# A change to a kernel

A Trainium2 kernel in raw Bass. Each change is traced through the code before it is run; then its result is given, and at the end why.

## The inputs

From the reference program:

~~~python
kernel_name = 'mk_early_fusion_d1_tok_img2048_r4_1f2298'
~~~

The reference program's inputs, by name, type and shape:

~~~text
x: float32 [8, 256, 64, 2]
txt: float32 [8, 128, 512]
L0_tok_log_dt: float32 [256]
L0_tok_log_w_real: float32 [256, 64]
L0_tok_w_imag: float32 [256, 64]
L0_attn_W_to_kv: float32 [128, 512]
L0_attn_W_compress: float32 [64, 128]
L0_attn_ln_gamma: float32 [64]
L0_attn_ln_beta: float32 [64]
L0_attn_W_q_comp: float32 [64, 64]
L0_attn_W_kv_comp: float32 [128, 64]
L0_attn_W_comp2lat: float32 [128, 64]
L0_attn_W_out_res: float32 [512, 128]
L0_attn_b_out_res: float32 [512]
L0_ffn_gate_weight: float32 [8, 512]
L0_ffn_gate_w: float32 [8, 352, 512]
L0_ffn_up_w: float32 [8, 352, 512]
L0_ffn_down_w: float32 [8, 512, 352]
L0_ffn_sh_gate_w: float32 [704, 512]
L0_ffn_sh_up_w: float32 [704, 512]
L0_ffn_sh_down_w: float32 [512, 704]
~~~

## The kernel

This version passes the check below. Parts that the changes do not touch are left out, as marked.

~~~python
from contextlib import ExitStack
import concourse.bass as bass
import numpy as np
from concourse import mybir
F32 = mybir.dt.float32
I32 = mybir.dt.int32
U32 = mybir.dt.uint32
F16 = mybir.dt.float16
ALU = mybir.AluOpType
ACT = mybir.ActivationFunctionType
AX = mybir.AxisListType
P = 128
B, H, N, D = 8, 256, 64, 512
TXT = 128
S = H + TXT
TB = S // P
NT = B * TB
ROWS = B * S
DC = 64
E, EG = 8, 4
F = 352
KC = D // P
FCH = [0, P, F - P]
BLK = 2 * KC * F + len(FCH) * D
NSH = 2
NB = NSH + E
SLOT_TILES = (2 * ROWS + E * (P - 1)) // P
# ... lines 28 to 32 left out
SCALE = DC**-0.5
# ... lines 34 to 38 left out
X_SCALE = 2.0**11
W_SCALE = 2.0**8
# ... lines 41 to 46 left out
GCH, UCH = 6, 5
# ... lines 48 to 53 left out
GATE_UNITS, UP_UNITS, HALF_M = (0, 2, 4, 5, 7, 9), (1, 3, 4, 6, 8, 10), 2
# ... lines 55 to 59 left out
class Steps:
    def __init__(self, sem, names, looped=False):
        self.sem, self.names, self.looped, self.done = sem, list(names), looped, 0
        assert len(set(self.names)) == len(self.names)
    def at(self, name, i=0):
        n = self.names.index(name) + 1
        if not self.looped:
            return n
        return (i + 1) * len(self.names) + n
    def last(self, i=0):
# ... lines 70 to 76 left out
def columns(items):
    cols, at = {}, 0
    for name, width in items:
        cols[name] = (at, at + width)
        at += width
    return cols, at
# ... lines 83 to 89 stand in the diff
    ("k_rot", P), ("v", P), ("gamma", 1), ("beta", 1), ("bias", D),
])
SIN_PI = 3.1415925
LIM = 0.5 - 2e-7
C1 = 6.28125
C2 = round((TWO_PI - C1) * 2**21) / 2**21
# ... lines 96 to 103 left out
def early_table():
    real = (np.arange(P) < HALF)[:, None]
    return fill(EARLY, NEARLY, {"phase": np.where(real, 0.0, -0.25), "half_pi": np.pi / 2, "half_pi_low": SIN_PI / 2})
def rope_table():
    dim = np.arange(0, DC, 2, dtype=np.float32) / np.float32(DC)
    inv = np.float32(1.0) / np.power(np.float32(10000.0), dim, dtype=np.float32)
    ang = (np.arange(S, dtype=np.float32)[:, None] * inv[None, :]).astype(np.float64)
    cos, sin = np.cos(ang).T, np.sin(ang).T
    p = np.arange(P)[:, None]
    return fill(ROPE, NROPE, {
        "cos": np.concatenate([cos] * 4), "sin": np.concatenate([-sin, sin, -sin, sin]),
        "mask": np.where(np.arange(P)[None, :] > p, NEG, 0.0),
    })
def late_table():
    p = np.arange(P)[:, None]
# ... lines 119 to 125 stand in the diff
    pad = np.zeros((P, SLOT_TILES, 2), np.uint32)
    pad[:, :, 0] = ROWS + np.arange(P)[:, None]
    return pad.reshape(P, -1)
def build(nc, a):
    with ExitStack() as ctx:
        def sb(name, shape, dt=F32):
            return ctx.enter_context(nc.sbuf_tensor(name, shape, dt))
        def sem(name):
            return ctx.enter_context(nc.semaphore(name))
        def steps(name, names, looped=False):
            return Steps(sem(name), names, looped)
# ... lines 137 to 140 left out
        gate_T = sb("gate_T", [P, KC * E])
        PS = ctx.enter_context(nc.psum_tensor("PS", [P, 8, 512], F32))
# ... lines 143 to 151 left out
        def lc(name):
            return late[:, LATE[name][0]:LATE[name][1]]
        ident = lc("ident")
        XT1_AT = NB * BLK - 3 * D
        HT0 = XT1_AT - NT * D
        htok = cut(big, HT0, NT, D)
# ... lines 158 to 167 left out
        MAG_B, CR, CI = cut(big, 0, Q), cut(big, 3 * Q, Q), cut(big, R2 + 9 * Q, Q)
        MAG_ZW = PS.rearrange("p b x -> p (b x)")
# ... lines 170 to 214 left out
        BASE, RHOB = cut(work, 12 * H, 3 * H), cut(work, 16 * H, 3 * H)
        DT, EW, WI, S_, KS, TH, SH, CH, RZ, RW, RHO, R, X1, X2 = (
            SA[0], SA[1], SA[2], SA[3], SA[4], SA[5], SA[6], SA[7], BASE[:, 0:H], BASE[:, H:2 * H], RHOB[:, 2 * H:3 * H], BASE[:, 2 * H:3 * H], SA[8], SA[9])
# ... lines 218 to 241 left out
        def tok_scalar(act):
            act.wait_ge(set_v.sem, set_v.at("xf2"))
            act.activation(XTH, XF, ACT.Tanh, scale=0.5).then_inc(set_a.now("xt"), 1)
            act.wait_ge(set_v.sem, set_v.at("rho"))
            act.activation(TH, RHO, ACT.Tanh, scale=0.5).then_inc(set_a.now("th"), 1)
            act.wait_ge(set_v.sem, set_v.at("rho64"))
            for j in range(AW):
                last = act.activation(by_8(MAG_ZW)[:, :, j], RHOB[:, 0:2 * H], ACT.Exp, scale=float(j))
            last.then_inc(set_a.now("mag_zw"), 1)
            act.wait_ge(set_v.sem, set_v.at("r2"))
            act.wait_ge(s_early, 16)
            act.activation(SH, R, ACT.Sin, scale=SIN_PI).then_inc(set_a.now("sh"), 1)
            act.activation(CH, R, ACT.Sin, scale=SIN_PI, bias=ec("half_pi_low")).then_inc(set_a.now("ch"), 1)
            act.wait_ge(set_v.sem, set_v.at("fw"))
            for g in GROUPS:
                for j in range(AW):
                    out = by_8(TURN[:, g * Q:(g + 1) * Q])[:, :, j]
                    if g == 2:
                        last = act.activation(out, R, ACT.Identity, scale=float(j), bias=ec("phase"))
                    else:
                        last = act.activation(out, (RZ, RW)[g], ACT.Copy, scale=float(j))
                last.then_inc(set_a.now(f"t{g}"), 1)
            for g in GROUPS:
                part = slice(g * Q, (g + 1) * Q)
                act.wait_ge(set_v.sem, set_v.at(f"gt{g}"))
                act.activation(SIN[:, part], KT[:, part], ACT.Sin, scale=(2 if g == 2 else -2) * SIN_PI).then_inc(set_a.now(f"sin{g}"), 1)
                act.activation(TURN[:, part], KT[:, part], ACT.Abs).then_inc(set_a.now(f"abs{g}"), 1)
                act.wait_ge(set_a.sem, set_a.at(f"abs{g}"))
                act.activation(COS[:, part], TURN[:, part], ACT.Sin, scale=-2 * SIN_PI, bias=ec("half_pi")).then_inc(set_a.now(f"cos{g}"), 1)
            for j in range(AW):
                last = act.activation(by_8(MAG_B)[:, :, j], RHO, ACT.Exp, scale=float(j))
            last.then_inc(set_a.now("mag_b"), 1)
            act.wait_ge(s_par, 16)
            act.wait_ge(set_g.sem, set_g.at("wsum"))
            for x, part, mean in (("kv", pc("to_kv"), ec("centre_kv")), ("c", pc("compress_T"), ec("centre_c"))):
                act.activation(part, part, ACT.Copy, accum_out=mean).then_inc(wb_a.now(x + "_sum"), 1)
                act.wait_ge(wb_a.sem, wb_a.at(x + "_sum"))
                act.activation(mean, mean, ACT.Copy, scale=-1.0 / (D if x == "kv" else DC)).then_inc(wb_a.now(x + "_mean"), 1)
# ... lines 280 to 353 left out
        def tok_vector(dve):
            v = nc.vector
            def own():
                dve.wait_ge(set_v.sem, set_v.last())
# ... lines 358 to 376 left out
            v.tensor_scalar(XTH.bitcast(I32), XK, 127.0, 2.0**23, ALU.add, ALU.mult).then_inc(set_v.now("xbits"), 1)
# ... lines 378 to 422 left out
            v.tensor_tensor(X2, TH, X2, ALU.subtract).then_inc(set_v.now("t2"), 1)
            own()
            v.tensor_tensor(X2, X2, X1, ALU.subtract).then_inc(set_v.now("er"), 1)
            v.scalar_tensor_tensor(X3, SH, 2.0, CH, ALU.mult, ALU.mult).then_inc(set_v.now("t3"), 1)
# ... lines 427 to 429 left out
            v.tensor_tensor(X1, X3, WI, ALU.mult).then_inc(set_v.now("p1"), 1)
# ... lines 431 to 515 left out
        def turn_y(pe, k):
# ... lines 517 to 519 left out
            for x in range(4):
                mm = pe.transpose(PS[:, 4 + k % 4, x * P:(x + 1) * P], Y[:, 4 * k + x, :], ident)
# ... lines 522 to 533 left out
        CN = alloc(PAIRS, 3, 2 * DC)
        KROT, TQ, TK, VS, OT = alloc(S), alloc(S), alloc(S), alloc(3, P), alloc(S)
        CSQ = alloc(2 * 6, DC)
        WO = alloc(D)
# ... lines 538 to 542 left out
        XS = [cut(big, (3 + k) * D, D).bitcast(F16) for k in range(3)]
        P_AT = [0, P, 3 * P]
        T_AT = [0, 3 * P, 5 * P]
        WEIGHTS16 = big[:].bitcast(F16)
# ... lines 547 to 550 left out
            return cut(work, at, *dims)
        ST, MV, RS, VT, CVAR, CRS = small(NT, 6), small(NT, 2), small(NT), small(NT), small(NT), small(NT)
        NMAX, NMS, SUM, RSUM = small(2, 3), small(2, 3), small(2, 3), small(2, 3)
        NORM, NB_MAX, KSC, OSC = small(MCH), small(6), small(1), small(1)
        LOG = small(NT, E)
        R3 = lambda: small(NT, E)
# ... lines 557 to 562 stand in the diff
        NTILE, TINCL, BASE = small(E), small(E), small(E)
        SL, SLT, PAY = small(2, NT), small(2, NT), small(2 * NT, 2)
        IDX = SLT.bitcast(U32)
        ident16 = small(P // 2).bitcast(F16)
        EXPT, EOFF = small(SLOT_TILES), small(SLOT_TILES).bitcast(I32)
        SLOTS = small(SLOT_TILES, 2)
        G_NUM = [small(2).bitcast(U32) for _ in range(4)]
        S_NUM = [small(2).bitcast(U32) for _ in range(2)]
        GATE16 = small(KC * E).bitcast(F16)
# ... lines 572 to 577 left out
        AC = [small(F).bitcast(F16) for _ in range(2)]
        XT = [small(D) for _ in range(2)]
        SG = [small(F) for _ in range(2)]
        AT = [small(3 * P).bitcast(F16) for _ in range(2)]
        YO = [small(D) for _ in range(2)]
        assert st_at[0] <= WORK
        EXPC = cut(work, sc_at, SLOT_TILES, E)
# ... lines 585 to 587 left out
        X16, XT16 = [x.bitcast(F16) for x in X], [x.bitcast(F16) for x in XT]
        def x_turned(tile, at):
            return tile[:, at:at + 3 * D].bitcast(F16).rearrange("p (t k x) -> p t k x", t=3, k=2 * KC)
# ... lines 591 to 594 left out
        A_HIGH, A_LOW = (cut(work, ro_at + 3 * D + k * GCH * S // 2, GCH * S // 2).bitcast(F16).rearrange("p (m x) -> p m x", m=GCH) for k in range(2))
# ... lines 596 to 605 left out
        x2_d, slots_d, out_d = a["x2"], a["slots"], a["out"]
        s_zero, s_padz, s_pad, s_gate16, s_id16 = (sem(n) for n in ("s_zero", "s_padz", "s_pad", "s_gate16", "s_id16"))
# ... lines 608 to 635 left out
        lg_x, lg_high, lg_low, lg_logit, lg_read = (sem(f"lg_{n}") for n in ("x", "high", "low", "logit", "read"))
        ff_p, ff_silu, ff_mul, ff_hi, ff_lo, ff_add = (sem(f"ff_{n}") for n in ("p", "silu", "mul", "hi", "lo", "add"))
# ... lines 638 to 661 left out
        def out_weights(pe):
            pe.wait_ge(set_g.sem, set_g.at("wsum"))
            pe.wait_ge(tr_a.sem, tr_a.at(f"bank{2 * B - 1}"))
            pe.matmul(PS[:, 7, :], pc("lat_2"), pc("out_res_T"), start=True, stop=True).then_inc(cm_p.now("wo"), 1)
# ... lines 666 to 668 left out
        def copy_compressed(act, p):
            act.wait_ge(cm_p.sem, cm_p.at(f"c{p}"))
            for half in range(2):
                bank = PS[:, C_BANK[p] + half, 0:3 * DC]
                act.activation(CN[:, p, half, :], bank[:, 0:2 * DC], ACT.Copy)
                last = act.activation(CN[:, p, 2, half * DC:(half + 1) * DC], bank[:, 2 * DC:3 * DC], ACT.Copy)
            last.then_inc(cm_a.now(f"cn{p}"), 1)
# ... lines 676 to 683 left out
        def own_ln():
            nc.vector.wait_ge(ln_v.sem, ln_v.last())
# ... lines 686 to 701 left out
        def cn_groups(p0, p1):
            return CN[:, p0:p1].rearrange("p q k (b d) -> p (q k b) d", d=DC)
        def squares(dve, g, p0, p1):
            v, at = nc.vector, slice(p0 * 6, p1 * 6)
            cn, sq = cn_groups(p0, p1), CSQ[:, 0:6 * (p1 - p0), :]
            dve.wait_ge(cm_a.sem, cm_a.at(f"cn{p1 - 1}"))
# ... lines 708 to 711 left out
            for p in range(p0, p1):
# ... lines 713 to 715 left out
        def scale_c(dve, g, p0, p1):
            at = slice(p0 * 6, p1 * 6)
            dve.wait_ge(ln_g.sem, ln_g.at(f"crs_{g}"))
            cn = cn_groups(p0, p1)
            nc.vector.tensor_tensor(cn, cn, CRS[:, at].unsqueeze(2).broadcast_to([P, (p1 - p0) * 6, DC]), ALU.mult).then_inc(
# ... lines 721 to 733 left out
        def c_scale(pool, g, p0, p1):
            at = slice(p0 * 6, p1 * 6)
            pool.wait_ge(ln_v.sem, ln_v.at(f"vc{p1 - 1}"))
            pool.tensor_tensor(CRS[:, at], CVAR[:, at], lc("minus_half")[:, at], ALU.pow).then_inc(ln_g.now(f"crs_{g}"), 1)
# ... lines 738 to 741 left out
        def gpsimd_prologue(pool):
            pool.wait_ge(tr_p.sem, tr_p.at("bank0"))
            pool.wait_ge(s_late, 16)
            pool.tensor_copy(ident16, ident).then_inc(s_id16, 1)
            pool.wait_ge(s_gate, 16)
            high, low = GATE16[:, 0:KC * E], GATE16[:, KC * E:2 * KC * E]
            pool.tensor_tensor(gate_T[:], gate_T[:], lc("w_scale").broadcast_to([P, KC * E]), ALU.mult).then_inc(s_gate16, 1)
            pool.wait_ge(s_gate16, 1)
            pool.tensor_copy(high, gate_T[:]).then_inc(s_gate16, 1)
            pool.wait_ge(s_gate16, 2)
            pool.tensor_tensor(low, gate_T[:], high, ALU.subtract).then_inc(s_gate16, 1)
            pool.memset(WO, 0.0).then_inc(s_zero, 1)
            pool.wait_ge(s_zero, 1)
            pool.dma_start(x2_d[ROWS:ROWS + P, :], WO.bitcast(F16)).then_inc(s_padz, 16)
            pool.dma_start(out_d[ROWS:ROWS + P, :], WO).then_inc(s_padz, 16)
            pool.dma_start(slots_d.rearrange("(p t) c -> p (t c)", p=P), a["pad"]).then_inc(s_slots0, 16)
            c_scale(pool, 0, 0, 1)
            bias(pool, 0)
            pool.wait_ge(s_padz, 32)
            pool.sem_inc(s_pad, 1)
        LATE_PIECES = [(block, k) for block in (1, 6, 4, 5, 7) for k in range(PIECES)]
        LATE_PIECES += [(8, k) for k in range(3)] + [(0, k) for k in range(PIECES)] + [(8, k) for k in range(3, PIECES)]
        LAST_FROM = LATE_PIECES.index((0, 0))
        SPLITS = SHARED_PIECES + len(LATE_PIECES)
        LATE_COUNT = [0] * (B * SH_UNITS)
        for n in range(43, B * SH_UNITS):
            u = UNITS[n][1]
            if n < 86:
                count_here = 0 if u in UP_UNITS else 2 if u >= MCH else 1
                LATE_COUNT[n] = min(count_here, LATE_PIECES.index((8, 0)) - PIECES - sum(LATE_COUNT))
            elif n < 94:
# ... lines 773 to 780 left out
        FIRST_OF = {block: SHARED_PIECES + LATE_PIECES.index((block, 0)) for block in (0, 1, 4, 5, 6, 7, 8)}
        def piece_of(q):
            return LATE_PIECES[q - SHARED_PIECES]
        def expert_of(block):
            return block if block < SHARED_BLOCK else block - NSH
        def piece_in(q):
            if q < SHARED_PIECES:
                return a["shared"][:, q * SP_COLS:(q + 1) * SP_COLS]
            block, k = piece_of(q)
            return a["weights"][expert_of(block)][:, k * PIECE:(k + 1) * PIECE]
        def piece_out(q, part):
# ... lines 792 to 794 left out
            block, k = piece_of(q)
            at = (2 * block + part) * BLK + k * PIECE
# ... lines 797 to 806 left out
        PLACES = [place(q) for q in range(SPLITS)]
        AHEAD = tuple(range(5, SHARED_PIECES)) + tuple(range(SHARED_PIECES + 4, SPLITS))
        def ahead(q):
            last = max((k for k in range(q) if PLACES[k] == PLACES[q]), default=q - 5)
# ... lines 811 to 833 left out
        def split(act, q):
# ... lines 835 to 857 left out
            act.activation(piece_out(q, 0), stage(q), ACT.Copy, scale=W_SCALE).then_inc(sp_high, 1)
        def split_low(dve, q):
# ... lines 860 to 862 left out
            nc.vector.scalar_tensor_tensor(piece_out(q, 1), stage(q), W_SCALE, piece_out(q, 0), ALU.mult, ALU.subtract).then_inc(sp_low, 1)
        def norms(pe):
            pe.wait_ge(nm_square, MCH)
            pe.wait_ge(wb_a.sem, wb_a.at("wb"))
            pe.matmul(PS[:, 7, 0:MCH], lc("ones"), NORM, start=True, stop=True).then_inc(nb_p, 1)
        def bound(dve):
            v = nc.vector
            def own():
                dve.wait_ge(nb_v.sem, nb_v.last())
            m = lambda k: NB_MAX[:, k:k + 1]
            dve.wait_ge(nb_p, 1)
            gate = PS[:, 7, 0:GATE_UNITS[-1] + 1]
            v.tensor_reduce(m(0), gate, AX.X, ALU.max).then_inc(nb_v.now("gmax"), 1)
# ... lines 876 to 881 left out
        def bound_scales(dve):
            v, m = nc.vector, lambda k: NB_MAX[:, k:k + 1]
            dve.wait_ge(nb_g.sem, nb_g.at("root"))
            v.tensor_scalar(KSC, m(5), TOP / D / (X_SCALE * W_SCALE), None, ALU.mult).then_inc(nb_v.now("ksc"), 1)
            v.scalar_tensor_tensor(OSC, m(4), D / TOP / W_SCALE, m(5), ALU.mult, ALU.mult).then_inc(nb_v.now("osc"), 1)
        def bound_root(pool):
            pool.wait_ge(nb_v.sem, nb_v.at("t_min"))
            pool.tensor_tensor(NB_MAX[:, 5:6], NB_MAX[:, 4:5], lc("minus_half")[:, 0:1], ALU.pow).then_inc(nb_g.now("root"), 1)
        def moments(dve, i, h):
# ... lines 891 to 897 left out
            dve.wait_ge(xm_v.sem, xm_v.last())
            v.tensor_scalar(RS[:, at], MV[:, at, 1], LN_EPS, X_SCALE**-2, ALU.add, ALU.mult).then_inc(did("m_eps"), 1)
        def deviation(pool, i, h):
            t0 = i * 6 + 3 * "ab".index(h)
            pool.wait_ge(xm_v.sem, xm_v.at(f"m_eps{i}{h}"))
            pool.tensor_tensor(RS[:, t0:t0 + 3], RS[:, t0:t0 + 3], lc("minus_half")[:, 0:3], ALU.pow).then_inc(xm_g.now(f"rs{i}{h}"), 1)
# ... lines 904 to 949 left out
        def ffn_tensor(pe, n0, n1):
            for n in range(n0, n1):
# ... lines 952 to 958 left out
                if u < MCH:
                    for c in range(KC):
                        at = 2 * SHARED0 + (u * KC + c) * P
                        high, low = (WEIGHTS16[:, at + part * NSH * BLK:at + part * NSH * BLK + P] for part in range(2))
# ... lines 963 to 979 left out
        def ffn_scalar(act, n0, n1):
            for n in range(n0, n1):
                b, u = UNITS[n]
                if u in GATE_UNITS:
# ... lines 984 to 992 left out
                    act.activation(SG_SH[g % 2][rows_of(m), :], PS[0:P // 2 if m == HALF_M else P, bank_of(n), 0:S], ACT.Silu,
                                   scale=1 / (X_SCALE * W_SCALE)).then_inc(ff_silu, 1)
# ... lines 995 to 1027 left out
        def read_logits(dve, k):
            dve.wait_ge(lg_logit, k + 1)
            b = LOGIT_ORDER[k]
            nc.vector.tensor_copy(LOG[:, 3 * b:3 * b + 3, :].rearrange("p t e -> p (t e)"), PS[:, 7, 0:3 * E]).then_inc(lg_read, 1)
# ... lines 1032 to 1070 left out
        def turn_probs(pe, i, bt):
            pe.wait_ge(at_a.sem, at_a.at(f"exp{bt}0_{i}"))
# ... lines 1073 to 1092 left out
        def out_tensor(pe, i):
            if i == 0:
                pe.wait_ge(cm_a.sem, cm_a.at("wo"))
            pe.wait_ge(at_a.sem, at_a.at(f"oT{i}"))
            for w in W6:
# ... lines 1098 to 1101 left out
                pe.matmul(PS[:, w % 3, :], OT[half, tb * P:(tb + 1) * P], WO[half, :], start=True, stop=True).then_inc(
# ... lines 1103 to 1106 left out
        def attn_tensor(pe):
# ... lines 1108 to 1128 left out
            pe.wait_ge(cm_a.sem, cm_a.at("wo"))
# ... lines 1130 to 1188 left out
        def own_at(dve):
            dve.wait_ge(at_v.sem, at_v.last())
# ... lines 1191 to 1433 left out
        def attn_gpsimd(pool):
# ... lines 1435 to 1455 left out
            pool.wait_ge(s_scat, 16 * 2 * NT)
            pool.dma_start(SLOTS.rearrange("p t c -> p (t c)").bitcast(U32), slots_d.rearrange("(p t) c -> p (t c)", p=P)).then_inc(
                s_slots, 16)
        def slot_writes(pool, n0, n1):
            for n in range(n0, n1):
                if n == 0:
                    pool.wait_ge(s_slots0, 16)
                    pool.wait_ge(ro_v.sem, ro_v.at("w1"))
# ... lines 1464 to 1466 left out
        def q_scalar(act, i):
            act.wait_ge(at_p.sem, at_p.at(f"ct{i}"))
            act.activation(CH_T, PS[:, 3, 0:S], ACT.Identity, scale=pc("gamma"), bias=pc("beta")).then_inc(at_a.now(f"chT{i}"), 1)
# ... lines 1470 to 1472 left out
        def exp_scalar(act, i):
            for bt in range(2):
                act.wait_ge(at_v.sem, at_v.at(f"nms{bt}_{i}"))
                for tb in (1, 2, 0):
                    act.activation(PR[bt][:, P_AT[tb]:P_AT[tb] + (tb + 1) * P], score(bt, tb), ACT.Exp,
                                   scale=SCALE, bias=NMS[:, bt, tb:tb + 1], accum_out=SUM[:, bt, tb:tb + 1]).then_inc(
                        at_a.now(f"exp{bt}{tb}_{i}"), 1)
# ... lines 1480 to 1499 left out
        def attn_scalar(act):
# ... lines 1501 to 1511 left out
                copy_turned(act, k)
            splits(act, 5, 6)
            copy_turned(act, 13)
            exp_scalar(act, 0)
            copy_turned(act, 15)
            probs_scalar(act, 0, 0)
            probs_scalar(act, 0, 1)
            act.wait_ge(cm_p.sem, cm_p.at("wo"))
            act.wait_ge(s_padz, 32)
            act.activation(WO, PS[:, 7, :], ACT.Copy).then_inc(cm_a.now("wo"), 1)
            splits(act, 6, 7)
            copy_compressed(act, 2)
            out_scalar(act, 0)
            splits(act, 7, 9)
            q_scalar(act, 1)
            rows_high(act, 0)
            splits(act, 9, 10)
# ... lines 1529 to 1603 left out
            act.wait_ge(ro_v.sem, ro_v.at("lsub"))
            act.activation(SC, SC, ACT.Exp, scale=1 / (X_SCALE * W_SCALE)).then_inc(ro_a.now("exp"), 1)
            ffn_splits(act, 63, B * SH_UNITS)
        def attn_sync(sp):
            def load(b, x, s):
                for t in range(3):
                    r = 3 * b + t
                    sp.wait_ge(s_x2[r % 3], 16 * (r // 3 + 1))
                    sp.dma_start_transpose(x[:, t], x2_d[r * P:(r + 1) * P, :]).then_inc(s, 16)
            def store_rows(b):
                for t in range(3 * b, 3 * b + 3):
                    sp.wait_ge(lg_low, t + 1)
                    sp.dma_start(x2_d[t * P:(t + 1) * P, :], XS[t % 3]).then_inc(s_x2[t % 3], 16)
            def store(b):
                for t in range(3):
                    sp.wait_ge(ff_add, 3 * b + t + 1)
                    sp.dma_start(out_d[(3 * b + t) * P:(3 * b + t + 1) * P, :], htile(b // 2, b % 2 * 3 + t)).then_inc(s_out[b], 16)
# ... lines 1621 to 1656 left out
            for t in range(4, SLOT_TILES):
                turn_rows(sp, t)
        def turn_rows(sp, t):
# ... lines 1660 to 1666 left out
                sp.wait_ge(ff_p, B * SH_UNITS)
            if t >= 4:
                sp.wait_ge(routed.up, t - 3)
            sp.dma_start_transpose(XT16[u].rearrange("p (k x) -> p k x", k=2 * KC), X16[u]).then_inc(s_xr[u], 16)
        ro_v = steps("ro_v", [
            "lmax", "lsub", "sum", "rsum", "score", "gs"]
# ... lines 1673 to 1679 stand in the diff
            nc.vector.wait_ge(ro_v.sem, ro_v.last())
        def did(name):
            return ro_v.now(name)
        def over(x, n):
            return x.unsqueeze(2).broadcast_to([P, NT, n])
        s_second = SEL[:, :, 0:EG]
        def route_logits():
# ... lines 1687 to 1689 left out
            nc.vector.tensor_tensor(SC, LOG, over(TMAX, E), ALU.subtract).then_inc(did("lsub"), 1)
        def pick(key, values, n, rank, best, sel, tmp):
# ... lines 1692 to 1694 left out
            nc.vector.tensor_tensor(tmp, values, over(best, n), ALU.is_equal).then_inc(did("eq_" + key), 1)
            own()
            nc.vector.tensor_tensor(tmp, tmp, lc(rank).unsqueeze(1).broadcast_to([P, NT, n]), ALU.mult).then_inc(did("rk_" + key), 1)
# ... lines 1698 to 1700 left out
            nc.vector.tensor_tensor(sel, tmp, over(TMAX, n), ALU.is_equal).then_inc(did("sel_" + key), 1)
            own()
            nc.vector.scalar_tensor_tensor(values, sel, -2.0, values, ALU.mult, ALU.add).then_inc(did("out_" + key), 1)
        def route_scores():
            nc.vector.wait_ge(ro_a.sem, ro_a.at("exp"))
# ... lines 1706 to 1710 left out
            nc.vector.tensor_tensor(SC, SC, over(M1, E), ALU.mult).then_inc(did("score"), 1)
            own()
            nc.vector.tensor_reduce(GS, SC.rearrange("p t (g e) -> p (t g) e", g=EG), AX.X, ALU.max).then_inc(did("gs"), 1)
        def route_groups_1():
            pick("g", GS, EG, "rank_g", M0, GSEL, GT)
        def route_groups_2():
            pick("h", GS, EG, "rank_g", M0, s_second, GT)
# ... lines 1718 to 1720 left out
            nc.vector.tensor_tensor(MS.rearrange("p t (g e) -> p (t g) e", g=EG), SC.rearrange("p t (g e) -> p (t g) e", g=EG),
                            GSEL.rearrange("p t g -> p (t g)").unsqueeze(2).broadcast_to([P, NT * EG, E // EG]),
                            ALU.mult).then_inc(did("ms"), 1)
        def route_experts_1():
            pick("0", MS, E, "rank_e", M0, SEL0, TMP)
        def route_experts_2():
            pick("1", MS, E, "rank_e", M1, SEL1, TMP)
            own()
            nc.vector.tensor_tensor(SEL, SEL0, SEL1, ALU.add).then_inc(did("sel"), 1)
        def route_counts():
            nc.vector.wait_ge(ro_p.sem, ro_p.at("count"))
            own()
            nc.vector.tensor_copy(TOT, PS[:, 7, NT * E:2 * NT * E].rearrange("p (t e) -> p e t", e=E)).then_inc(did("tot"), 1)
            nc.vector.tensor_copy(MS.rearrange("p t e -> p (t e)"), PS[:, 7, 0:NT * E]).then_inc(did("before"), 1)
            own()
            flat = lambda x: x.rearrange("p e t -> p (e t)")
            nc.vector.tensor_tensor_scan(flat(INCL), lc("scan"), flat(TOT), 0.0, ALU.mult, ALU.add).then_inc(did("incl"), 1)
            own()
            nc.vector.tensor_scalar(NTILE, INCL[:, :, NT - 1], 1.0 / P, 0.5 - 1.0 / (2 * P), ALU.mult, ALU.add).then_inc(did("nt"), 1)
# ... lines 1740 to 1744 left out
            nc.vector.tensor_tensor_scan(TINCL, lc("one_e"), NTILE, 0.0, ALU.mult, ALU.add).then_inc(did("tincl"), 1)
# ... lines 1746 to 1749 left out
        def route_slots():
# ... lines 1751 to 1753 left out
            nc.vector.tensor_tensor(INCL, INCL, BASE.unsqueeze(2).broadcast_to([P, E, NT]), ALU.add).then_inc(did("exclb"), 1)
            own()
            nc.vector.tensor_tensor(SC, MS, INCL.rearrange("p e t -> p t e"),
                            ALU.add).then_inc(did("slot"), 1)
# ... lines 1758 to 1762 left out
        def route_table():
# ... lines 1764 to 1766 left out
            nc.vector.tensor_scalar(SLT, SLT, MAGIC, None, ALU.add).then_inc(did("t2"), 1)
            own()
            nc.vector.tensor_scalar(SLT, SLT, MAGIC, None, ALU.subtract).then_inc(did("t3"), 1)
            own()
            nc.vector.tensor_scalar(SL, SL, float(SLOT_TILES), None, ALU.mult).then_inc(did("i56"), 1)
            own()
            nc.vector.scalar_tensor_tensor(IDX, SLT, 1.0 - P * SLOT_TILES, SL, ALU.mult, ALU.add).then_inc(did("idx"), 1)
            for k in range(2):
                nc.vector.tensor_copy(PAY[:, k * NT:(k + 1) * NT, 0].bitcast(U32), lc("token")).then_inc(did(f"tok{k}"), 1)
            for k, m in enumerate((M0, M1)):
                own()
                nc.vector.tensor_copy(PAY[:, k * NT:(k + 1) * NT, 1], m).then_inc(did(f"w{k}"), 1)
        def route_offsets():
            own()
            nc.vector.tensor_tensor(EXPC[0:1], lc("slot_tile")[0:1].unsqueeze(2).broadcast_to([1, SLOT_TILES, E]),
                            TINCL[0:1].unsqueeze(1).broadcast_to([1, SLOT_TILES, E]), ALU.is_ge).then_inc(did("cmp"), 1)
            own()
            nc.vector.tensor_reduce(EXPT[0:1], EXPC[0:1], AX.X, ALU.add).then_inc(did("exp"), 1)
# ... lines 1785 to 1791 stand in the diff
            nc.vector.tensor_tensor(EXPT[0:1], EXPT[0:1], past, ALU.add).then_inc(did("block"), 1)
            own()
            nc.vector.tensor_tensor(EXPT[0:1], EXPT[0:1], last, ALU.add).then_inc(did("block7"), 1)
            own()
            nc.vector.tensor_scalar(EOFF[0:1], EXPT[0:1], float(2 * BLK), None, ALU.mult).then_inc(did("eoff"), 1)
        def count(pe):
            pe.wait_ge(ro_v.sem, ro_v.at("sel"))
            sel = SEL.rearrange("p t e -> p (t e)")
            pe.matmul(PS[:, 7, 0:NT * E], lc("before"), sel, start=True, stop=True)
            pe.matmul(PS[:, 7, NT * E:2 * NT * E], lc("ones"), sel, start=True, stop=True).then_inc(ro_p.now("count"), 1)
        class Moe:
            def __init__(self, name, tiles, nb, per, head):
                self.tiles, self.nb, self.units = tiles, nb, tiles * nb
                self.per, self.head = per, head
                self.tt = per // nb
                self.turns = (self.units - head) // per
                assert head + self.turns * per + 1 == self.units and self.tt % 2 == 0
                (self.gate, self.up, self.down, self.aturn, self.silu, self.acopy, self.mul,
                 self.top, self.top2, self.inv, self.high, self.low, self.y) = (sem(f"{name}_{k}") for k in (
                     "gate", "up", "down", "aturn", "silu", "acopy", "mul",
                     "top", "top2", "inv", "high", "low", "y"))
            def run(self, eng, slot, between=None):
                for c in range(self.head):
                    slot(0, c)
                    if between is not None:
                        between(c)
                with eng.Fori(0, self.turns) as i:
                    for c in range(self.head, self.head + self.per):
                        slot(i, c)
                slot(self.turns, self.head)
            def unit(self, i, c):
                return i * self.per + c
            def tile(self, i, t):
                return i * self.tt + t
            def from_(self, i, c, n):
                return not isinstance(i, int) or c >= n
# ... lines 1828 to 1834 stand in the diff
            nb = m.nb
            def passes(out, x_high, x_low, w_high, w_low, start, stop):
                pe.matmul(out, x_high, w_high, start=start, stop=False)
                pe.matmul(out, x_high, w_low, start=False, stop=False)
                return pe.matmul(out, x_low, w_high, start=False, stop=stop)
            def product(i, c, k, wo):
                bank, done = ((GB[c % 2], m.gate), (UB[c % 2], m.up))[k]
                x = XT16[c % 4]
                for ch in range(KC):
                    at = (k * KC + ch) * F
                    mm = passes(PS[:, bank, 0:F], x[:, ch * P:(ch + 1) * P], x[:, (KC + ch) * P:(KC + ch + 1) * P],
                                wo(at, F, P), wo(BLK + at, F, P), ch == 0, ch == KC - 1)
                mm.then_inc(done, 1)
            def turn_a(i, c):
                u = c % 2
                pe.wait_ge(m.low, m.unit(i, c + 1))
                if m.from_(i, c, 1):
                    pe.wait_ge(m.acopy, m.unit(i, c))
                for part in range(2):
                    for j, at in enumerate(FCH):
                        to = (part * len(FCH) + j) * P
                        mm = pe.transpose(PS[:, TBK, :].bitcast(F16)[:, to:to + P], AC[u][:, part * F + at:part * F + at + P], ident16)
                mm.then_inc(m.aturn, 1)
            def down(i, c):
                u = c % 2
                wo = offset(pe, i, c)
                pe.wait_ge(m.acopy, m.unit(i, c + 1))
                if m.from_(i, c, 2):
                    pe.wait_ge(m.y, m.unit(i, c - 1))
                for j in range(len(FCH)):
                    at = 2 * KC * F + j * D
                    high, low = (AT[u][:, (part * len(FCH) + j) * P:(part * len(FCH) + j + 1) * P] for part in range(2))
                    mm = passes(PS[:, OB[u], :], high, low, wo(at, D, P), wo(BLK + at, D, P), j == 0, j == len(FCH) - 1)
                mm.then_inc(m.down, 1)
            def slot(i, c):
                wo = offset(pe, i, c)
                pe.wait_ge(x_sem[c % 4], (i + c // 4 + 1) * 16)
                if m.from_(i, c, 2):
# ... lines 1873 to 1884 stand in the diff
            nb = m.nb
            def copy_a(i, c):
                act.wait_ge(m.aturn, m.unit(i, c + 1))
# ... lines 1888 to 1917 stand in the diff
                dve.wait_ge(m.mul, m.unit(i, c + 1))
                if m.from_(i, c, 2):
                    dve.wait_ge(m.y, m.unit(i, c - 1))
                v.tensor_reduce(top, a, AX.X, ALU.max, apply_absolute_value=True).then_inc(m.top, 1)
                dve.wait_ge(m.top, m.unit(i, c + 1))
                v.tensor_scalar(top, top, 1 / TOP, TINY, ALU.mult, ALU.max).then_inc(m.top2, 1)
                dve.wait_ge(m.top2, m.unit(i, c + 1))
                if m.from_(i, c, 2):
                    dve.wait_ge(m.high, m.unit(i, c - 1))
                v.reciprocal(inv, top).then_inc(m.inv, 1)
                dve.wait_ge(m.inv, m.unit(i, c + 1))
# ... lines 1929 to 1940 stand in the diff
        def at_tile(x, i, t):
            return x[:, t + i * routed.tt:t + i * routed.tt + 1] if isinstance(i, int) else x[:, bass.ds(i * routed.tt + t, 1)]
# ... lines 1943 to 1949 stand in the diff
            def numbers(i, t):
                x = SLOTS.rearrange("p t c -> p (t c)").bitcast(U32)
                return x[:, 2 * t:2 * t + 2] if isinstance(i, int) else x[:, bass.ds(i * 8 + t * 2, 2)]
            def gather(i, t):
                u = t % 4
                if t >= 4:
                    pool.wait_ge(s_xr[u], (i + t // 4) * 16)
                pool.tensor_copy(G_NUM[u], numbers(i, t)).then_inc(s_gi, 1)
                pool.wait_ge(s_gi, i * 4 + (t + 1))
                pool.sem_inc(s_go, 1)
                pool.indirect_dma_start(X16[u], None, x2_d, bass.IndirectOffsetOnAxis(ap=G_NUM[u][:, 0:1], axis=0)).then_inc(
# ... lines 1961 to 1978 stand in the diff
            gather(0, 0)
            gather(0, 1)
            pool.wait_ge(ff_p, after(B - 1, MCH - 1))
            for t in range(2, ahead):
                gather(0, t)
            for b in range(B):
# ... lines 1985 to 1988 left out
            turns = (SLOT_TILES - ahead - 4) // 4
            with pool.Fori(0, turns) as i:
                for t in range(4, 8):
                    gather(i, t + ahead)
                    scatter(i, t)
            for t in range(4 * turns + 4, SLOT_TILES):
# ... lines 1995 to 2001 stand in the diff
                if k == 0:
                    act.wait_ge(s_nine, 16)
                at = 2 * LAST_BLOCK * BLK + k * PIECE
                act.activation(big16[:, at:at + PIECE], big[:, SHARED0 + k * PIECE:SHARED0 + (k + 1) * PIECE], ACT.Copy, scale=W_SCALE).then_inc(nine_high, 1)
        def nine_vector(dve, i, c):
            k = c - NINE_FROM
            if 0 <= k < PIECES:
                at = 2 * LAST_BLOCK * BLK + k * PIECE
                dve.wait_ge(nine_high, k + 1)
                nc.vector.scalar_tensor_tensor(big16[:, at + BLK:at + BLK + PIECE], big[:, SHARED0 + k * PIECE:SHARED0 + (k + 1) * PIECE], W_SCALE,
                                               big16[:, at:at + PIECE], ALU.mult, ALU.subtract).then_inc(nine_low, 1)
        block = ctx.enter_context(nc.Block())
        @block.sync
# ... lines 2015 to 2017 left out
        @block.scalar
        def _(act):
# ... lines 2020 to 2022 left out
            act.dma_start(big[:, SHARED0:SHARED0 + BLK], a["weights"][E - 1]).then_inc(s_nine, 16)
            moe_scalar(act, routed, nine_scalar)
        @block.gpsimd
# ... lines 2026 to 2029 left out
        @block.vector
        def _(dve):
# ... lines 2032 to 2034 left out
            moe_vector(dve, routed, routed_result, nine_vector)
        @block.tensor
        def _(pe):
            tok_tensor(pe)
            attn_tensor(pe)
            pe.wait_ge(ro_v.sem, ro_v.at("eoff"))
            low_done(pe, SPLITS - 1)
            def between(c):
                if c == 0:
                    pe.wait_ge(ff_add, NT)
                elif c == routed.head - 1:
                    pe.wait_ge(nine_low, PIECES)
            moe_tensor(pe, routed, routed_offset, s_xr, between)
def declare(nc, a):
    a["x2"] = nc.dram_tensor("x2_dram", (ROWS + P, 2 * D), F16, kind="Internal").ap()
    a["slots"] = nc.dram_tensor("slots_dram", (SLOT_TILES * P, 2), U32, kind="Internal").ap()
    a["out"] = nc.dram_tensor("out_dram", (ROWS + P, D), F32, kind="ExternalOutput").ap()
def layouts(x):
    def both(t):
        return np.concatenate([t, t], 0)
    def twice(w):
        t = np.zeros((2 * DC, 2 * DC), w.dtype)
        t[:DC, :DC] = w
        t[DC:, DC:] = w
        return t
    def chunks(w):
        return w.T.reshape(KC, P, -1).transpose(1, 0, 2)
    def block(gate, up, down):
        d = np.zeros((len(FCH) * P, D), down.dtype)
        d[:2 * P], d[5 * P - F:] = down.T[:2 * P], down.T[2 * P:]
        return np.concatenate([chunks(gate).reshape(P, -1), chunks(up).reshape(P, -1),
                               d.reshape(len(FCH), P, D).transpose(1, 0, 2).reshape(P, -1)], 1)
    def shared_block():
        gate, up, down = (x[f"L0_ffn_sh_{k}_w"] for k in ("gate", "up", "down"))
        half = np.concatenate([gate[UCH * P:], up[UCH * P:]], 0)
        order = []
        for m in range(UCH):
            if m == HALF_M:
                order.append(half)
            order += [gate[m * P:(m + 1) * P], up[m * P:(m + 1) * P]]
        both_T = np.concatenate(order, 0).T.reshape(KC, P, MCH, P).transpose(1, 2, 0, 3).reshape(P, -1)
        last = np.concatenate([np.zeros((P // 2, D), down.dtype), down.T[UCH * P:]], 0)
        d = np.insert(down.T[:UCH * P].reshape(UCH, P, D), HALF_M, last, 0).transpose(1, 0, 2).reshape(P, -1)
        return np.concatenate([both_T, d], 1)
    wq, wk, wv = x["L0_attn_W_q_comp"], x["L0_attn_W_kv_comp"][:DC], x["L0_attn_W_kv_comp"][DC:]
    rot = (np.arange(DC) + DC // 2) % DC
    order = np.arange(H).reshape(2, NCHUNK, HC // 2).transpose(1, 0, 2).reshape(-1)
    c = x["x"][:, order].transpose(2, 1, 0, 3)
    out = {
# ... lines 2084 to 2088 left out
        "gate_T": chunks(x["L0_ffn_gate_weight"]).reshape(P, KC * E),
        "shared": shared_block(),
        "weights": np.stack([block(x["L0_ffn_gate_w"][n], x["L0_ffn_up_w"][n], x["L0_ffn_down_w"][n]) for n in range(E)]),
        "early": early_table(), "late": late_table(), "rope": rope_table(), "pad": pad_table(),
# ... lines 2093 to 2111 left out
~~~

## The check

Each version is built for the chip and then run in the instruction-level simulator with its race detector on. The run must end, and the outputs must be finite and agree with the reference within bounds. A version can fail by a data race, a semaphore race, a deadlock, NaN or inf, wrong values, a read of memory that it has not written, or a refusal by the build. The simulator fills memory that was never written with NaN and refuses most reads of bytes that still belong to an earlier tile. The race detector takes semaphore waits and drains, with what follows from them, as order. Queue order serves between TensorE's matmuls and transposes, except in the row-tile case below; on another engine it does not order a compute instruction's write after an earlier compute instruction's read, whatever the distance. It also counts as data races, when nothing orders them, two engines on one PSUM bank and 32-partition quadrant, reads included; two matmuls from different row tiles of one tiling mode into one bank and quadrant; and two Pool instructions in which different Q7 cores both read or both write the same 16 partitions, the cores being counted from each operand's start partition. A wait on an engine's compute instruction covers its earlier compute instructions. Most reads of SBUF or PSUM bytes last written under another tensor's name are refused, padding included.

## Change 1, to the kernel above

~~~diff
--- before.py
+++ after.py
@@ -83,7 +83,7 @@
 EARLY, NEARLY = columns([("phase", 1), ("half_pi", 1), ("half_pi_low", 1), ("centre_kv", 1), ("centre_c", 1)])
 ROPE, NROPE = columns([("cos", S), ("sin", S), ("mask", P)])
 LATE, NLATE = columns([
-    ("ident", P), ("before", P), ("ones", P), ("rank_g", EG), ("rank_e", E), ("one_e", E), ("slot_tile", SLOT_TILES), ("token", NT), ("scan", E * NT), ("minus_half", NT), ("w_scale", 1),
+    ("ident", P), ("before", P), ("ones", P), ("rank_g", EG), ("rank_e", E), ("one_e", E), ("slot_tile", SLOT_TILES), ("others", SLOT_TILES), ("token", NT), ("scan", E * NT), ("minus_half", NT), ("w_scale", 1),
 ])
 PAR, NPAR = columns([
     ("to_kv", D), ("compress_T", DC), ("out_res_T", D), ("lat_2", 2 * DC), ("q", P), ("q_rot", P), ("k", P),
@@ -119,7 +119,7 @@
     return fill(LATE, NLATE, {
         "ident": np.eye(P), "before": p < np.arange(P)[None, :], "ones": 1.0,
         "rank_g": EG - np.arange(EG), "rank_e": E - np.arange(E), "one_e": 1.0,
-        "slot_tile": np.arange(SLOT_TILES), "token": np.arange(NT)[None, :] * P + p,
+        "slot_tile": np.arange(SLOT_TILES), "others": (np.arange(SLOT_TILES) + 1) // 2 * 16, "token": np.arange(NT)[None, :] * P + p,
         "scan": np.tile(np.arange(NT) > 0, E), "minus_half": -0.5, "w_scale": W_SCALE,
     })
 def pad_table():
@@ -557,6 +557,7 @@
         sc_at = st_at[0]
         SC, MS, SEL0, SEL1, SEL, TMP = R3(), R3(), R3(), R3(), R3(), R3()
         GS, GT, GSEL = small(NT, EG), small(NT, EG), small(NT, EG)
+        LANDED = GS.rearrange("p t g -> p (t g)")[:, 0:SLOT_TILES].bitcast(I32)
         M01, TMAX = small(2, NT), small(NT)
         M0, M1 = M01[:, 0, :], M01[:, 1, :]
         TOT, INCL = small(E, NT), small(E, NT)
@@ -1673,7 +1674,7 @@
             + [f"{x}{k}" for k in "gh" for x in ("max_", "eq_", "rk_", "mrk_", "sel_", "out_")] + ["gsel", "ms"]
             + [f"{x}{k}" for k in "01" for x in ("max_", "eq_", "rk_", "mrk_", "sel_", "out_")] + ["sel"]
             + ["tot", "before", "incl", "nt", "nt2", "nt3", "tincl", "base", "base2", "excl", "exclb", "slot"]
-            + ["p0", "r0", "p1", "r1", "t", "t2", "t3", "i56", "idx", "tok0", "tok1", "w0", "w1", "cmp", "exp", "expc", "exp2", "exp7", "block", "block7", "eoff"])
+            + ["p0", "r0", "p1", "r1", "t", "t2", "t3", "i56", "idx", "tok0", "tok1", "w0", "w1", "cmp", "exp", "expc", "same", "landed", "exp2", "exp7", "block", "block7", "eoff"])
         ro_a = steps("ro_a", ["exp"])
         ro_p = steps("ro_p", ["count"])
         def own():
@@ -1785,7 +1786,10 @@
             own()
             nc.vector.tensor_scalar(EXPT[0:1], EXPT[0:1], float(E - 1), None, ALU.min).then_inc(did("expc"), 1)
             own()
-            past, last = EXPC[0:1, :, 0], EXPC[0:1, :, 1]
+            past, last, same = EXPC[0:1, :, 0], EXPC[0:1, :, 1], EXPC[0:1, 1:, 2]
+            nc.vector.tensor_tensor(same, EXPT[0:1, 1:], EXPT[0:1, 0:SLOT_TILES - 1], ALU.is_equal).then_inc(did("same"), 1)
+            own()
+            nc.vector.scalar_tensor_tensor(LANDED[0:1, 1:], same, -16.0, lc("others")[0:1, 1:], ALU.mult, ALU.add).then_inc(did("landed"), 1)
             nc.vector.tensor_scalar(past, EXPT[0:1], float(SHARED_BLOCK), float(NSH), ALU.is_ge, ALU.mult).then_inc(did("exp2"), 1)
             nc.vector.tensor_scalar(last, EXPT[0:1], float(E - 1), float(LAST_BLOCK - E + 1 - NSH), ALU.is_ge, ALU.mult).then_inc(did("exp7"), 1)
             own()
@@ -1828,7 +1832,8 @@
         routed = Moe("ro", SLOT_TILES, 1, 4, 11 + (SLOT_TILES - 4) % 4)
         s_x, s_xr = [sem(f"s_x{u}") for u in range(4)], [sem(f"s_xr{u}") for u in range(4)]
         s_nine, nine_high, nine_low = sem("s_nine"), sem("nine_high"), sem("nine_low")
-        s_gi, s_si, s_add, s_added, s_go = (sem(n) for n in ("s_gi", "s_si", "s_add", "s_added", "s_go"))
+        s_gi, s_si, s_go = (sem(n) for n in ("s_gi", "s_si", "s_go"))
+        s_add = [sem(f"s_add{u}") for u in range(2)]
         GB, UB, TBK, OB = (1, 2), (3, 4), 5, (6, 7)
         big16 = big[:].bitcast(F16)
         def moe_tensor(pe, m, offset, x_sem, between=None):
@@ -1873,12 +1878,13 @@
                     pe.wait_ge(m.silu, m.unit(i, c - 1))
                     pe.wait_ge(m.mul, m.unit(i, c - 1))
                 product(i, c, 0, wo)
+                if m.from_(i, c, 2):
+                    down(i, c - 2)
+                product(i, c, 1, wo)
                 if m.from_(i, c, 1):
                     turn_a(i, c - 1)
-                product(i, c, 1, wo)
-                if m.from_(i, c, 1):
-                    down(i, c - 1)
             m.run(pe, slot, between)
+            down(m.turns, m.head - 1)
             turn_a(m.turns, m.head)
             down(m.turns, m.head)
         def moe_scalar(act, m, split=None):
@@ -1888,30 +1894,32 @@
                 if m.from_(i, c, 2):
                     act.wait_ge(m.down, m.unit(i, c - 1))
                 act.activation(AT[c % 2], PS[:, TBK, :].bitcast(F16)[:, 0:2 * len(FCH) * P], ACT.Copy).then_inc(m.acopy, 1)
-            def slot(i, c):
+            def high(i, c):
                 u = c % 2
-                act.wait_ge(m.gate, m.unit(i, c + 1))
-                if m.from_(i, c, 2):
-                    act.wait_ge(m.low, m.unit(i, c - 1))
-                act.activation(SG[u], PS[:, GB[u], 0:F], ACT.Silu, scale=1 / (X_SCALE * W_SCALE)).then_inc(m.silu, 1)
-                if m.from_(i, c, 1):
-                    copy_a(i, c - 1)
                 act.wait_ge(m.inv, m.unit(i, c + 1))
                 if m.from_(i, c, 2):
                     act.wait_ge(m.aturn, m.unit(i, c - 1))
                 act.activation(AC[u][:, 0:F], SG[u], ACT.Copy, scale=ARC[:, u:u + 1]).then_inc(m.high, 1)
+            def slot(i, c):
+                if m.from_(i, c, 2):
+                    copy_a(i, c - 2)
+                act.wait_ge(m.gate, m.unit(i, c + 1))
+                if m.from_(i, c, 2):
+                    act.wait_ge(m.low, m.unit(i, c - 1))
+                act.activation(SG[c % 2], PS[:, GB[c % 2], 0:F], ACT.Silu, scale=1 / (X_SCALE * W_SCALE)).then_inc(m.silu, 1)
+                if m.from_(i, c, 1):
+                    high(i, c - 1)
                 if split is not None and isinstance(i, int):
                     split(act, i, c)
             m.run(act, slot)
+            copy_a(m.turns, m.head - 1)
+            high(m.turns, m.head)
             copy_a(m.turns, m.head)
         def moe_vector(dve, m, result, split=None, between=None):
             v = nc.vector
             def slot(i, c):
                 u = c % 2
                 a, top, inv = SG[u], AMX[:, u:u + 1], ARC[:, u:u + 1]
-                if m.from_(i, c, 2):
-                    dve.wait_ge(m.down, m.unit(i, c - 1))
-                    result(dve, i, c - 2)
                 dve.wait_ge(m.silu, m.unit(i, c + 1))
                 dve.wait_ge(m.up, m.unit(i, c + 1))
                 v.scalar_tensor_tensor(a, a, 1 / (X_SCALE * W_SCALE * W_SCALE), PS[:, UB[u], 0:F], ALU.mult, ALU.mult).then_inc(m.mul, 1)
@@ -1929,12 +1937,14 @@
                 dve.wait_ge(m.high, m.unit(i, c + 1))
                 v.scalar_tensor_tensor(AC[u][:, F:2 * F], a, inv, AC[u][:, 0:F], ALU.mult, ALU.subtract).then_inc(
                     m.low, 1)
+                if m.from_(i, c, 1):
+                    dve.wait_ge(m.down, m.unit(i, c))
+                    result(dve, i, c - 1)
                 if split is not None and isinstance(i, int):
                     split(dve, i, c)
             m.run(dve, slot, between)
-            for c in (m.head - 1, m.head):
-                dve.wait_ge(m.down, m.unit(m.turns, c + 1))
-                result(dve, m.turns, c)
+            dve.wait_ge(m.down, m.unit(m.turns, m.head + 1))
+            result(dve, m.turns, m.head)
         def routed_offset(pe, i, c):
             wo = pe.value_load(at_tile(EOFF[0:1], i, c), min_val=0, max_val=(NB - 2) * 2 * BLK)
             return lambda at, width, k: big16[0:k, bass.ds(wo + at, width)]
@@ -1943,7 +1953,7 @@
         def routed_result(dve, i, t):
             u = t % 2
             if routed.from_(i, t, 2):
-                dve.wait_ge(s_added, routed.tile(i, t))
+                dve.wait_ge(s_add[u], (i * (routed.tt // 2) + t // 2) * 16)
             nc.vector.tensor_scalar(YO[u], PS[:, OB[u], :], AMX[:, u:u + 1], at_tile(SLOTS[:, :, 1], i, t), ALU.mult,
                                     ALU.mult).then_inc(routed.y, 1)
         def routed_gpsimd(pool):
@@ -1961,18 +1971,23 @@
                     s_x[u], 16)
             def scatter(i, t):
                 u = t % 2
+                if t >= 2:
+                    pool.wait_ge(s_add[u], (i * 2 + t // 2) * 16)
                 pool.tensor_copy(S_NUM[u], numbers(i, t)).then_inc(s_si, 1)
-                if t >= 1:
-                    pool.wait_ge(s_add, (i * 4 + t) * 16)
-                pool.sem_inc(s_added, 1)
+                if 1 <= t < 3:
+                    pool.wait_ge(s_add[1 - u], (t + 1) // 2 * 16)
+                elif t >= 3:
+                    at = LANDED[0:1, t:t + 1] if isinstance(i, int) else LANDED[0:1, bass.ds(i * 4 + t, 1)]
+                    pool.wait_ge(s_add[1 - u], pool.value_load(at, min_val=16, max_val=16 * SLOT_TILES))
                 pool.wait_ge(s_si, i * 4 + (t + 1))
                 pool.wait_ge(routed.y, i * 4 + (t + 1))
                 pool.sem_inc(s_go, 1)
                 pool.indirect_dma_start(out_d, bass.IndirectOffsetOnAxis(ap=S_NUM[u][:, 0:1], axis=0), YO[u], None,
-                                        compute_op=ALU.add).then_inc(s_add, 16)
+                                        compute_op=ALU.add).then_inc(s_add[u], 16)
             ahead = 5
             pool.wait_ge(s_slots, 16)
             pool.wait_ge(s_pad, 1)
+            pool.wait_ge(ro_v.sem, ro_v.at("landed"))
             low_done(pool, SHARED_PIECES + LAST_FROM - 1)
             for u in range(3):
                 pool.wait_ge(s_x2[u], B * 16)
@@ -1995,7 +2010,8 @@
                 if t + ahead < SLOT_TILES:
                     gather(0, t + ahead)
                 scatter(0, t)
-            pool.wait_ge(s_add, SLOT_TILES * 16)
+            for u in range(2):
+                pool.wait_ge(s_add[u], (SLOT_TILES + 1 - u) // 2 * 16)
         def nine_scalar(act, i, c):
             k = c - NINE_FROM
             if 0 <= k < PIECES:
~~~

### Trace

1. The hunks, in order.
 - LATE columns and table: new "others", 55 wide. SLOT_TILES = (6144 + 1016)//128 = 55.
 - LANDED: an int32 view of the first 55 of GS's 24*4 = 96 columns.
 - ro_v names: "same" and "landed" after "expc".
 - route_offsets: two Vector ops, writing EXPC column 2 and LANDED.
 - Semaphores: s_add and s_added become s_add[0..1].
 - PE slot: down runs two units late, turn_a moves after the up product (banks 5, 6, 7).
 - ACT slot: copy_a two units late, high one late.
 - DVE slot: result moves to the slot's end, one unit late.
 - routed_result, scatter and the tail wait use s_add[u]. Pool waits for "landed".

2. Sizes. routed has head 11 + 51%4 = 14 and turns (55-14)//4 = 10; 14 + 40 + 1 = 55 matches the assert. The late table grows by 220 bytes per partition; the total cannot be formed from the printed lines.

3. New Vector ops. `same` is EXPC[0:1,1:,2], 54 elements, over EXPT[1:] and EXPT[0:54], after own() for "expc". own() precedes LANDED, whose inputs are `same` and "others"; all operands start at partition 0, so their quadrants agree. Do exp2 and exp7 disturb them? They write EXPC columns 0 and 1 and read EXPT, so no bytes are shared. Name order same, landed, exp2 follows issue order.

4. Is LANDED overwritten? EXPC spans 440 columns from sc_at. GS starts after six 192-column tiles if `small` packs in order, so EXPC ends well before it. GS's last printed writer is out_h, ordered through the own() chain. Lines 585 to 587, which may place other tiles, are left out. Pool reads it after `pool.wait_ge(ro_v.sem, ro_v.at("landed"))`.

5. PE against ACT, slot c = 2. PE: gate(2), down(0), up(2), turn_a(1). down(0) needs acopy >= 1. ACT slot 2 begins with copy_a(0), needing aturn >= 1, given by turn_a(0) at the end of PE slot 1. That needed low >= 1, hence high(0), in ACT slot 1 after Silu(1), whose gate(1) PE had already produced. No cycle. Middle c = 20: down(18) needs copy_a(18) in ACT slot 20, which needs turn_a(18) in PE slot 19: the same chain. Tail: slot 54 does down(52) and turn_a(53), then down(53), turn_a(54), down(54). ACT's tail is copy_a(53), high(54), copy_a(54). Each unit appears once.

6. Buffer reuse. AC[u] at high(c-1): `m.aturn, m.unit(i, c - 1)` evaluated for c-1 gives >= c-2, so turn_a(c-3) is done. SG[u] at Silu(c): low >= c-1 covers unit c-2. Bank 5: turn_a(c-1) waits acopy >= c-1. AT: copy_a(c-2) waits down >= c-3, covering unit c-4. OB: down(c-2) waits y >= c-3, covering unit c-4. AMX: y >= c-1 before top(c) covers result(c-2). ARC: inv(c) follows low(c-2) through Silu(c)'s wait. All close.

7. DVE result at the slot's end: can it wait on itself? Slot c waits down(c-1), which PE issues in slot c+1 after gate(c+1). That slot's front waits on silu and mul are for >= c, units up to c-1, already past. DVE slot c+1 then needs up(c+1), after down(c-1). This closes, except around `between`: after slot 13 PE waits nine_low >= PIECES, while DVE slot 13's result(12) needs down(12) from PE slot 14. A nine piece placed in slot 13 would hang, because split follows result. NINE_FROM and PIECES are left out. For slot 12, down(11) lies in PE slot 13, before that wait, so pieces up to c = 12 are safe. Not decided by printed lines.

8. YO and the semaphores. routed_result waits s_add[u] >= (t//2)*16: t = 2 gives 16, tile 0; in the loop t = 13, i = 0 gives 96, odd tiles 1..11, six of them; t = 54 (i = 10, t = 14) gives (20+7)*16 = 432, even tiles 0..52, 27 of them. scatter makes the same wait before S_NUM[u] is rewritten. Each s_add thus has one DMA in flight, as the Trainium skill's DMA page asks (one semaphore per in-flight slot). The tail waits 28*16 and 27*16, for 28 even and 27 odd tiles. Counts are right, and no ambiguous wait arises.

9. The relaxed order. Scatter t waits s_add[1-u] >= (t+1)//2*16, covering t-1, unless t >= 3 and tiles t-1 and t have equal EXPT; then 16 less, covering only t-3. For t = 5: 48 or 32. Does anything else order t-1 before t? routed.y(t) depends on s_add[u] (t-2), s_si on a copy; neither implies that t-1 landed. So two accumulating scatters into out_d are in flight on purpose, safe only if their rows are disjoint.

10. Are they? Within one expert real tokens are distinct. The pads are not: `pad[:, :, 0] = ROWS + np.arange(P)[:, None]` gives every unused slot at position p the same row 3072+p, which is in out_d. Expert e's pads lie in its last tile, and the next tile belongs to e+1, so there the full wait holds.

11. The end is different. Tiles past the used count get EXPT = 8, and `float(E - 1), None, ALU.min` makes it 7, equal to expert 7's tiles and to each other. With 6144 entries, 48 tiles of data plus partial tiles of eight experts, 55 are used only if total padding is 896. Average padding near 64 per expert gives about 52, so roughly tiles 52, 53 and 54 are pure pad.

12. Follow t = 54: same = 1, LANDED = 27*16... check: (54+1)//2 = 27, times 16 = 432, less 16 = 416, which is odd tiles 1..51. Tile 53 need not have landed. Tiles 53 and 54 both add into rows 3072..3199, unordered. The Trainium skill's DMA page says an accumulate reads its destination and writes later, and another accumulate landing between is lost; it tells the author to wait for the earlier semaphore. The added weight is 0 (pad words are zero), so values do not suffer, but the accesses overlap with no order. The old `pool.wait_ge(s_add, (i * 4 + t) * 16)` gave that order for every tile.

13. Weighing. Most certain is the unordered pair of scatter-adds on the pad rows of out_d: it holds on every schedule for any routing leaving at least two spare tiles, or one after a partly filled tile of expert 7. The possible hang at slot 13 rests on unseen constants, and a head of at least 11 suggests the pieces end earlier. Values should stay right. What remains uncertain is whether the detector resolves rows of an indirect DMA; by row or by whole tensor, the pair is reported. Forecast: a data race in DRAM.

Verdict before the run: it fails with a data race (chance of passing: 36 in 100).

### Result

The version failed with a data race.

~~~text
RaceCondition: Single-core race (core 0)
READ(out_dram) without proper synchronization with prior op WRITE(out_dram) that updates s_add0 to 432, but this READ only waited on s_add0 >= 416. Both are SDMA packets (numbered per (queue, engine) ring, over the whole run, in the order their producers registered them): prior is packet #159 on SWDGE queue 0 (qPoolDynamic) engine 8; current is packet #160 on SWDGE queue 0 (qPoolDynamic) engine 8: same ring (engine 8), but no packet from #159 up to (not including) #160 carries DMB, and a bit on the later packet itself orders nothing before it. Remedy: DMB on the earlier packet (or one between  [cut]
Prior Instruction I-2302 :  PL DMACopy out=[dt.float32@out_dram_set:[[512, 3200], [1, 512]]] in=[dt.float32@work_set+7736:[[8784, 128], [1, 512]], dt.uint32@work_set+2927:[[8784, 128], [1, 1]], R[Pool_last_index_2300]] queue=qPoolDynamic mode=Copy oob_is_err=True cce_op=AluOpType.add single_packet=False ant_dge_precooked=False  update:S[s_add0]+=16
Current Instruction I-2320 :  PL DMACopy out=[dt.float32@out_dram_set:[[512, 3200], [1, 512]]] in=[dt.float32@work_set+8248:[[8784, 128], [1, 512]], dt.uint32@work_set+2929:[[8784, 128], [1, 1]], R[Pool_last_index_2318]] queue=qPoolDynamic mode=Copy oob_is_err=True cce_op=AluOpType.add single_packet=False ant_dge_precooked=False  update:S[s_add1]+=16
~~~

## Trying a fix

Steps 10 to 12 found this: I-2302 is tile 52 (`s_add0` to 432), I-2320 tile 53, whose wait shrank to 416; the clamp makes spare tiles equal expert 7. Packets #159 and #160 are unordered. `same` needs the expert number before `min`, for the later tile.

~~~diff
--- before.py
+++ after.py
@@ -1675,5 +1675,5 @@
             + [f"{x}{k}" for k in "01" for x in ("max_", "eq_", "rk_", "mrk_", "sel_", "out_")] + ["sel"]
             + ["tot", "before", "incl", "nt", "nt2", "nt3", "tincl", "base", "base2", "excl", "exclb", "slot"]
-            + ["p0", "r0", "p1", "r1", "t", "t2", "t3", "i56", "idx", "tok0", "tok1", "w0", "w1", "cmp", "exp", "expc", "same", "landed", "exp2", "exp7", "block", "block7", "eoff"])
+            + ["p0", "r0", "p1", "r1", "t", "t2", "t3", "i56", "idx", "tok0", "tok1", "w0", "w1", "cmp", "exp", "same", "expc", "landed", "exp2", "exp7", "block", "block7", "eoff"])
         ro_a = steps("ro_a", ["exp"])
         ro_p = steps("ro_p", ["count"])
@@ -1785,8 +1785,8 @@
             nc.vector.tensor_reduce(EXPT[0:1], EXPC[0:1], AX.X, ALU.add).then_inc(did("exp"), 1)
             own()
+            past, last, same = EXPC[0:1, :, 0], EXPC[0:1, :, 1], EXPC[0:1, 1:, 2]
+            nc.vector.scalar_tensor_tensor(same, EXPT[0:1, 0:SLOT_TILES - 1], float(E - 1), EXPT[0:1, 1:], ALU.min, ALU.is_equal).then_inc(did("same"), 1)
+            own()
             nc.vector.tensor_scalar(EXPT[0:1], EXPT[0:1], float(E - 1), None, ALU.min).then_inc(did("expc"), 1)
-            own()
-            past, last, same = EXPC[0:1, :, 0], EXPC[0:1, :, 1], EXPC[0:1, 1:, 2]
-            nc.vector.tensor_tensor(same, EXPT[0:1, 1:], EXPT[0:1, 0:SLOT_TILES - 1], ALU.is_equal).then_inc(did("same"), 1)
             own()
             nc.vector.scalar_tensor_tensor(LANDED[0:1, 1:], same, -16.0, lc("others")[0:1, 1:], ALU.mult, ALU.add).then_inc(did("landed"), 1)
~~~

A spare tile now compares 8 with at most 7, so it keeps the full wait, also right after expert 7's padded last tile. Used tiles of one expert keep the relaxed wait, and their rows differ. Waits separate `same`, the clamp and `landed`, and the name order follows. The failing run had already issued tile 53, past the suspected slot 13 hang. The remaining risk is a fault in the last tile or in the values, which looks small. Chance of passing: 87 in 100.

The patched version passed the check.

The pass confirms that the full wait for spare tiles ends the race, and that the shortened wait is accepted between full and partly filled tiles of one expert. The patched version was not run on a chip. The patch cures the fault: `same` stays 0 for every spare tile. It gives up only the overlap of a spare tile's scatter with the one before. The printed lines show no other place to mend.

## Why change 1 failed

The deciding rule is the Trainium skill's DMA page: sharing an engine or a queue does not order a DMA's read after an earlier DMA's write of the same bytes, and an accumulate must wait for the semaphore of an earlier DMA on the same bytes. Before the change, `pool.wait_ge(s_add, (i * 4 + t) * 16)` made each scatter wait for all earlier ones, so shared pad rows did no harm.

On a chip an update could be lost, but pad inputs and weights are zero, so it would be zero added to zero: only the checker objects.

The trace in hindsight. Steps 9 to 12 reached the real cause; step 10 found the shared pad row and step 11 the clamp that makes spare tiles compare equal.

Step 12 worked tiles 53 and 54, a pair with the same fault (432 - 16 = 416 on s_add1); the reported pair is one earlier. Step 11's count of spare tiles was an estimate. Since 53 is reported rather than 52, likely tile 52 is expert 7's partly filled last tile and 53 the first spare.

Step 13 left open whether the detector resolves the rows of an indirect DMA. It does: the patched version keeps the shortened wait between used tiles of one expert and passes. Step 7's possible hang rested on the left-out NINE_FROM and PIECES; the patched version leaves those lines alone and ran to its end. Steps 2 and 4 also rested partly on left-out lines.

To carry over. When a change drops the wait between two accumulating scatters because their indices are said to be disjoint, check the filler entries and the clamped tail tiles as well as the real ones.
